# A change to a kernel

A Trainium2 kernel in raw Bass. Each change is traced through the code before it is run; then its result is given, and at the end why.

## The inputs

From the reference program:

~~~python
kernel_name = 'mk_adaln_ffn_d2_seqx_r2_0e5e32'
~~~

The reference program's inputs, by name, type and shape:

~~~text
x: float32 [32, 128, 1024]
itok_B_1_198: int32 [32]
itok_B_0_6: int32 [32]
L0_cond_weights: float32 [200, 128, 128]
L0_ffn_gate_w: float32 [64, 1024]
L0_ffn_wg: float32 [64, 1024, 384]
L0_ffn_wu: float32 [64, 1024, 384]
L0_ffn_wd: float32 [64, 384, 1024]
L1_cond_W: float32 [1024, 1024]
L1_cond_A: float32 [8, 16, 1024]
L1_cond_Bm: float32 [8, 1024, 16]
L1_cond_scalings: float32 [8]
L1_ffn_base_w: float32 [1024, 1024]
L1_ffn_base_b: float32 [1024]
L1_ffn_router_w: float32 [8, 1024]
L1_ffn_router_b: float32 [8]
L1_ffn_lora_A: float32 [8, 1024, 16]
L1_ffn_lora_B: float32 [8, 16, 1024]
~~~

## The kernel

This version passes the check below. Parts that the changes do not touch are left out, as marked.

~~~python
from contextlib import ExitStack
import concourse.bass as bass
from concourse import mybir
F32 = mybir.dt.float32
F32R = mybir.dt.float32r
BF16 = mybir.dt.bfloat16
I32 = mybir.dt.int32
ALU = mybir.AluOpType
ACT = mybir.ActivationFunctionType
AX_X = mybir.AxisListType.X
P = 128
NB = 32
D = 1024
E = 64
I = 384
CAP = 256
TOK = NB * P
NA = 8
R = 16
NX = D + NA + NA * R
CG = [(0, 392), (392, 784), (784, NX)]
MW = NX + 2 * R
XA = [784, NX + R]
ORD = [8, 0, 1, 2, 3, 4, 5, 6, 7]
UN = 1536
NRAW = 4
NHL = 8
NY = 4
# ... lines 29 to 33 left out
class Count:
    def __init__(self, eng, sem):
        self.eng, self.sem, self.n = eng, sem, 0
    def mark(self, ins):
        self.n += 1
        ins.then_inc(self.sem, 1)
        return self.n
    def link(self, ins):
        self.eng.wait_ge(self.sem, self.mark(ins))
def adaln_ffn_kernel(nc, x, cond, adap, w0, gate_w, wg, wu, wd, W, A, Bm, scal,
                     base_w, base_b, router_w, router_b, lora_A, lora_B, out):
# ... lines 45 to 47 left out
    yd = nc.dram_tensor("yd", (TOK + P, D), F32, kind="Internal").ap()
    yd4 = yd.rearrange("t (f s) -> (t f) s", f=4)
    wdr = nc.dram_tensor("wdr", (TOK + P, E), F32, kind="Internal").ap()
    acc = nc.dram_tensor("accd", (TOK + P, D), F32, kind="Internal").ap()
    tab = nc.dram_tensor("tabd", (E * NB + 1, P), F32, kind="Internal").ap()
    tab_v = tab[0:E * NB, :].rearrange("(e i) t -> i e t", i=NB)
    atd = nc.dram_tensor("atd", (NA * P, 2 * P), F32, kind="Internal").ap()
    m8d = nc.dram_tensor("m8d", (3 * P, NX), F32, kind="Internal").ap()
    with ExitStack() as ctx:
        def sb(name, shape, dt, stack=None):
            return (stack or ctx).enter_context(nc.sbuf_tensor(name, shape, dt))
        def sem(name):
            return ctx.enter_context(nc.semaphore(name))
        ps = ctx.enter_context(nc.psum_tensor("ps", [P, 8, 512], F32))
        def bank(b, a=0, z=512, p=P):
            return ps[0:p, b, a:z]
# ... lines 64 to 78 left out
        laR = sb("laR", [P, 8, NA, R], F32)
        bmR = sb("bmR", [P, 8, NA, R], F32)
        moe = ExitStack()
        raw = sb("raw", [P, NRAW, UN], F32, moe)
        rt0 = ExitStack()
        wall = sb("wall", [P, 16, P], F32, rt0)
        yrow = sb("yrow", [P, NY, D], F32, rt0)
        rt0.close()
        hH = sb("hH", [P, 3, CAP], F32R, moe)
        hL = sb("hL", [P, 3, CAP], F32R, moe)
        ot = sb("ot", [P, 2, D], F32, moe)
        Wg = sb("Wg", [P, 2, 2, E], F32, moe)
        tokf = sb("tokf", [P, 4, 2], F32, moe)
        tq = sb("tq", [P, 4, 4, 2], F32, moe)
        idx4 = sb("idx4", [P, 4, 8], I32, moe)
        gu = sb("gu", [P, 2, CAP], F32, moe)
        sil = sb("sil", [P, CAP], F32, moe)
        prod = sb("prod", [P, CAP], F32, moe)
        G = sb("G", [P, 2, 2, P], F32, moe)
        Gj = sb("Gj", [P, 2, P], F32, moe)
        cnt = sb("cnt", [P, 2], F32, moe)
        yts = ExitStack()
        sb("ygap0", [P, UN], F32, yts)
        yTH = sb("yTH", [P, 2, 8, 2 * P], F32R, yts)
# ... lines 103 to 108 stand in the diff
        xt = sb("xt", [P, 4, D], F32, rt)
        gHL = sb("gHL", [P, 8, 2 * E], F32R, rt)
        lgt = sb("lgt", [P, 2, 2 * P], F32, rt)
        eye2 = sb("eye2", [P, E], F32, rt)
        gw = raw[0:E, 0, 0:D]
        gwp = raw[0:E, 1, 0:D]
        zrow = sb("zrow", [P, 256], F32, rt)
        macc = sb("macc", [P, NB + 1, E], BF16, rt)
        mask = sb("mask", [P, 4, E], BF16, rt)
        lgs = sb("lgs", [P, 4, E], F32, rt)
        top8 = sb("m8", [P, 4, 8], F32, rt)
        condi = sb("condi", [P, NB], I32, rt)
        adi = sb("adi", [P, NB], I32, rt)
        cidx = sb("cidx", [P, NB], I32, rt)
# ... lines 123 to 133 left out
        sm = sb("sm", [P, 4], F32, rt)
        rc = sb("rc", [P, 4], F32, rt)
        e32 = sb("e32", [P, 2, E], F32, rt)
        tacc = sb("tacc", [P, 2, E], F32, rt)
        ct = sb("ct", [E, 4, P], F32, rt)
        cb = sb("cb", [P, 8, E], F32, rt)
        wy = sb("wy", [P, NB, E], F32, rt)
        rt.close()
        Xg = sb("Xg", [P, 2, 4, 256], F32, moe)
        XR = sb("XR", [P, 2, 4, 8, 32], F32, moe)
        XX = sb("XX", [P, 2, 8, 2 * CAP], F32R, moe)
        moe.close()
        x1 = sb("x1", [P, 6, D], F32)
        MH = sb("MH", [P, 8, MW], F32R)
        ML = sb("ML", [P, 8, MW], F32R)
# ... lines 149 to 154 stand in the diff
        BL = sb("BL", [P, 8, NX], F32R, pre)
        pre.close()
        ar, lb, arp = x1[:, 4, :], x1[:, 5, :], x1[:, 1, :]
        def xq(t):
            return (bmR if t % 2 else laR)[:, :, :, :].rearrange("p q a r -> p (q a r)")
        def wr(k):
            return x1[:, 2 + k % 2, :].rearrange("p (q d) -> p q d", q=8)
        xT = sb("xT", [P, 8, 8, P], F32R)
        m8 = sb("m8a", [P, 2, NX], F32R)
        lbH = sb("lbH", [P, D], F32R)
        lbL = sb("lbL", [P, D], F32R)
        bias = sb("bias", [P, D], F32)
        rb = sb("rb", [P, NA], F32)
        xas = sb("xas", [P, P], F32)
        xaS = sb("xaS", [P, P], F32R)
        lg2 = sb("lg2", [P, NA], F32)
# ... lines 171 to 175 left out
        e2 = sb("e2", [P, 2, NA], F32)
        g2 = sb("g2", [P, NA], F32)
        sm2 = sb("sm2", [P, 2], F32)
        gate = sb("gate", [P, NA], F32)
# ... lines 180 to 182 left out
        osb = sb("osb", [P, 3, D], F32)
# ... lines 184 to 191 left out
        d_small, d_bc, d_gw, d_la = sem("d_small"), sem("d_bc"), sem("d_gw"), sem("d_la")
# ... lines 193 to 196 left out
        d_ys = [sem(f"d_ys{i}") for i in range(NY)]
# ... lines 198 to 204 left out
        s_pc, s_cst, s_cidx, s_dv, s_zr = sem("s_pc"), sem("s_cst"), sem("s_cidx"), sem("s_dv"), sem("s_zr")
        s_gt, s_gh, s_gl = sem("s_gt"), sem("s_gh"), sem("s_gl")
        s_Y, s_yr, s_yq, s_T, s_yh, s_yl = sem("s_Y"), sem("s_yr"), sem("s_yq"), sem("s_T"), sem("s_yh"), sem("s_yl")
        s_lt, s_lte, s_lg = sem("s_lt"), sem("s_lte"), sem("s_lg")
        s_z, s_e, s_wy, s_mask, s_cum = sem("s_z"), sem("s_e"), sem("s_wy"), sem("s_mask"), sem("s_cum")
        s_cte, s_cb, s_idx = sem("s_cte"), sem("s_cb"), sem("s_idx")
        d_raw = [sem(f"d_raw{i}") for i in range(NRAW)]
        s_H, s_L, s_up, s_dn = sem("s_H"), sem("s_L"), sem("s_up"), sem("s_dn")
        s_tq, s_f, s_c2, s_gs = sem("s_tq"), sem("s_f"), sem("s_c2"), sem("s_gs")
        s_hh, s_hl = sem("s_hh"), sem("s_hl")
        s_x0, s_h0 = sem("s_x0"), sem("s_h0")
        s_sl, s_hp, s_out, s_tok, s_wc = sem("s_sl"), sem("s_hp"), sem("s_out"), sem("s_tok"), sem("s_wc")
        d_g = [sem(f"d_g{i}") for i in range(2)]
        d_xg = [sem(f"d_xg{i}") for i in range(2)]
# ... lines 219 to 225 stand in the diff
        d_ab, d_bi = sem("d_ab"), sem("d_bi")
        d_x1 = [sem(f"d_x1{i}") for i in range(6)]
        d_xq = [sem(f"d_xq{i}") for i in range(2)]
        s_xr, s_arp = sem("s_xr"), sem("s_arp")
        d_o = [sem(f"d_o{i}") for i in range(3)]
        s_at, s_ath, s_atl, s_lbh, s_lbl = sem("s_at"), sem("s_ath"), sem("s_atl"), sem("s_lbh"), sem("s_lbl")
        s_xh, s_xl = sem("s_xh"), sem("s_xl")
        s_xa, s_xat, s_xah, s_xal = sem("s_xa"), sem("s_xat"), sem("s_xah"), sem("s_xal")
        d_at, d_m8, s_xc, s_k8 = sem("d_at"), sem("d_m8"), sem("s_xc"), sem("s_k8")
        d_ga = [sem(f"d_ga{i}") for i in range(2)]
        d_gm = [sem(f"d_gm{i}") for i in range(2)]
        s_mz, s_xz = sem("s_mz"), sem("s_xz")
        s_mm, s_z2, s_e2, s_mg, s_mt, s_mth, s_mtl = [sem(n) for n in ("s_mm", "s_z2", "s_e2", "s_mg", "s_mt", "s_mth", "s_mtl")]
        s_lo, s_fin, s_pb, s_pad = sem("s_lo"), sem("s_fin"), sem("s_pb"), sem("s_pad")
# ... lines 240 to 246 left out
        def unit_src(n):
            k, e = units[n]
            h = 0 if k[1] == "A" else 1
            if k[0] == "d":
                return wd[e].rearrange("(j p) h -> p j h", p=P)[:, :, h * 512:(h + 1) * 512]
            v = (wg if k[0] == "g" else wu)[e].rearrange("(p k) i -> p k i", k=8)
            return v[:, 4 * h:4 * h + 4, :]
        def unit_dst(n):
            j = 3 if units[n][0][0] == "d" else 4
            return raw[:, n % NRAW, :].rearrange("p (j c) -> p j c", j=j)
        def wait_retired(eng, n):
            k, e = units[n]
            if k[0] == "d":
# ... lines 260 to 266 stand in the diff
        @block.sync
        def _(eng):
            def load_t(i):
                eng.dma_start(xt[:, i % 4, :], x_r[i * P:(i + 1) * P, :]).then_inc(d_x[i % 4], 16)
            eng.dma_start(condi[:, :], bcast(cond, NB)).then_inc(d_small, 16)
            load_t(0)
            eng.dma_start(gw, gate_w).then_inc(d_gw, 16)
            load_t(1)
            eng.dma_start(adi[:, :], bcast(adap, NB)).then_inc(d_bc, 16)
            load_t(2)
            for a in range(NA):
                eng.dma_start(scp[R * a:R * a + R, :],
                              scal[a:a + 1].rearrange("(a n) -> a n", a=1).to_broadcast([R, 1])).then_inc(d_bc, 16)
# ... lines 280 to 317 left out
            for n in range(len(units)):
                if n < NRAW:
                    i = NB - NRAW + n
                    eng.wait_ge(d_ys[i % NY], 16 * (i // NY + 1))
# ... lines 322 to 328 left out
                if n >= 8 and n - 8 + FILL < len(rest):
                    fill(n - 8 + FILL)
                if n >= 100 and n % 4 == 0 and n < 100 + 4 * NA:
                    e = (n - 100) // 4
                    with nc.allow_non_contiguous_dma(reason="64-byte rows"):
                        eng.dma_start(laR[:, :, e, :],
                                      lora_A[e].rearrange("(q p) r -> p q r", p=P)).then_inc(d_la, 16)
                        eng.dma_start(bmR[:, :, e, :],
                                      Bm[e].rearrange("(q p) r -> p q r", p=P)).then_inc(d_la, 16)
            def load_w(k):
                with nc.allow_non_contiguous_dma(reason="128-byte runs"):
                    for f in range(4):
                        c = f * 256 + 32 * k
# ... lines 342 to 363 stand in the diff
                eng.wait_ge(s_ml, 1)
                for h in range(3):
                    eng.dma_start(m8d[h * P:(h + 1) * P, :], (ML if h == 1 else MH)[:, 7, 0:NX].bitcast(F32))\
                       .then_inc(d_m8, 16)
            def store_at():
                eng.wait_ge(s_atl, 2)
                for h, T in enumerate((MH, ML)):
                    eng.dma_start(atd[:, h * P:(h + 1) * P].rearrange("(a p) c -> p a c", p=P),
                                  T[:, 6, 0:D].rearrange("p (a c) -> p a c", a=NA).bitcast(F32)).then_inc(d_at, 16)
            store_m8()
            for k in range(2, 8):
                eng.wait_ge(s_wl, k)
                load_w(k)
                if k == 4:
                    store_at()
            def load_x(t):
                eng.dma_start(x1[:, t % 6, :], acc[t * P:(t + 1) * P, :]).then_inc(d_x1[t % 6], 16)
# ... lines 381 to 383 left out
            eng.wait_ge(s_wl, 8)
# ... lines 385 to 394 left out
            eng.wait_ge(s_wl, 9)
            load_x(3)
            eng.wait_ge(s_m, 9)
            eng.dma_start(bias[:, :], bcast(base_b, D)).then_inc(d_bi, 16)
            eng.dma_start(rb[:, :], bcast(router_b, NA)).then_inc(d_bi, 16)
# ... lines 400 to 403 left out
            for t in range(4, NB + 6):
# ... lines 405 to 407 left out
                if t < NB:
                    eng.dma_start(x1[:, t % 6, :], acc[t * P:(t + 1) * P, :]).then_inc(d_x1[t % 6], 16)
# ... lines 410 to 412 left out
            for n, g in enumerate((2, 0, 1)):
                a, z = CG[g][0], min(CG[g][1], D)
# ... lines 415 to 419 left out
        def _(eng):
# ... lines 421 to 424 left out
            eng.affine_select(out=ident[:, :], in_=ident[:, :], compare_op=ALU.not_equal, fill=1.0,
                              base=0, pattern=[[-1, P]], channel_multiplier=1)
            eng.affine_select(out=tri[:, :], in_=tri[:, :], compare_op=ALU.is_ge, fill=0.0,
                              base=0, pattern=[[1, P]], channel_multiplier=-1)
            eng.iota(pf[:, :], [[0, 1]], base=0, channel_multiplier=1, allow_small_or_imprecise_dtypes=True)
            eng.iota(slot[:, :], [[P, 2]], base=0, channel_multiplier=1, allow_small_or_imprecise_dtypes=True)
            eng.iota(dum[:, :], [[0, 1]], base=TOK, channel_multiplier=1, allow_small_or_imprecise_dtypes=True)
            eng.iota(e32[:, :, :], [[0, 2], [NB, E]], base=0, channel_multiplier=0,
# ... lines 433 to 441 left out
            eng.affine_select(out=comp[:, :], in_=comp[:, :], compare_op=ALU.is_ge, fill=0.0,
                              base=-1, pattern=[[-1, P]], channel_multiplier=1)
            eng.iota(srow[:, :], [[1, CAP]], base=0, channel_multiplier=0,
# ... lines 445 to 456 left out
            def gather_rows():
                eng.wait_ge(d_z, 16 * 4)
                for s in range(NY):
                    eng.wait_ge(d_ys[s], 16 * len(range(s, NB, NY)))
# ... lines 461 to 528 left out
            eng.wait_ge(s_m, 9)
# ... lines 530 to 536 left out
            for t in range(NB):
                eng.wait_ge(d_x1[t % 6], 16 * (t // 6 + 1))
                eng.tensor_tensor(x1[:, t % 6, :], x1[:, t % 6, :], bias[:, :], ALU.add).then_inc(s_pb, 1)
# ... lines 540 to 543 left out
        def _(eng):
# ... lines 545 to 558 left out
            def turn(i):
                for f, there in enumerate((s_yr, s_yq)):
# ... lines 561 to 563 left out
                    for q in range(4):
                        k = 4 * f + q
                        mm = eng.transpose(bank(2 + f, q * P, (q + 1) * P), yrow[:, i % NY, k * P:(k + 1) * P],
# ... lines 567 to 653 left out
            def up(e):
                eng.wait_ge(s_vl, 2 * e + 2)
                for b in range(3):
                    n = 3 * e + b
                    if n >= 2:
                        eng.wait_ge(s_gs, n - 1)
# ... lines 660 to 671 left out
                                eng.matmul(bank(out, 0, CAP), wl, xx[:, 0:CAP], start=False, stop=False)
                                mm = eng.matmul(bank(out), wh, xx, start=False, stop=(k == 7))
                    mm.then_inc(s_up, 1)
            def down(e):
                eng.wait_ge(s_L, pos[("dB", e)] + 1)
                for j in range(3):
                    eng.wait_ge(s_hl, 3 * e + j + 1)
                    for o in range(4):
                        c, h = divmod(o, 2)
                        if j == 0 and e:
                            eng.wait_ge(s_out, 4 * (e - 1) + o + 1)
                        s = (pos[("dA" if h == 0 else "dB", e)] + 2) % NHL
                        for m, (X, Wt) in enumerate([(hH, HR), (hL, HR), (hH, LR)]):
                            mm = eng.matmul(bank(4 + o), X[:, j, c * P:(c + 1) * P], Wt[:, s, j * 512:(j + 1) * 512],
# ... lines 686 to 709 stand in the diff
            for e in range(E):
                up(e)
                down(e)
            turn_b(16)
            eng.wait_ge(s_bl, 18)
            for j in range(9):
                eng.wait_ge(s_wl, j + 1)
                if j >= 2:
                    eng.wait_ge(s_ml, j - 1)
                if j == 1:
                    eng.wait_ge(s_out, 4 * E)
                if j == 3:
                    eng.wait_ge(s_arp, 1)
                    for f in range(2):
# ... lines 724 to 728 left out
                for q in range(8):
                    for m, (X, Y) in enumerate([(WH, BH), (WH, BL), (WL, BH)]):
# ... lines 731 to 733 left out
                mm.then_inc(s_m, 1)
# ... lines 735 to 752 left out
            def lora(t, groups=(0, 1, 2)):
# ... lines 754 to 757 left out
                for m, (X, Y) in enumerate([(mgH, lbH), (mgH, lbL), (mgL, lbH)]):
                    for g in groups:
                        a, z = CG[g]
                        z = min(z, D)
# ... lines 762 to 821 left out
        def _(eng):
            def evac_y(i):
                if i >= NY:
                    eng.wait_ge(d_ys[i % NY], 16 * (i // NY))
                    eng.wait_ge(s_T, 2 * (i - NY) + 1)
                eng.wait_ge(s_Y, 2 * i + 1)
                eng.activation(yrow[:, i % NY, 0:512].rearrange("q (f j a) -> q f a j", f=2, j=8),
                               bank(0).rearrange("q (f a j) -> q f a j", f=2, j=8), ACT.Copy).then_inc(s_yr, 1)
            def store_y(i):
                eng.wait_ge(s_yr, i + 1)
                eng.wait_ge(s_yq, i + 1)
                eng.dma_start(yd[i * P:(i + 1) * P, :], yrow[:, i % NY, :]).then_inc(d_ys[i % NY], 16)
            def high_y(i, f):
# ... lines 835 to 838 left out
                eng.activation(yTH[:, p % 2, 4 * f:4 * f + 4, c * P:(c + 1) * P],
                               bank(2 + f).rearrange("p (k t) -> p k t", k=4), ACT.Copy).then_inc(s_yh, 1)
            def evac_l(p):
# ... lines 842 to 844 left out
                eng.activation(lgt[:, p % 2, :], bank(4, 0, 2 * P), ACT.Copy).then_inc(s_lte, 1)
            def copy_l(p):
# ... lines 847 to 851 left out
                eng.activation(lgs[:, b:b + 2, :], bank(5, 0, 2 * E).rearrange("p (c e) -> p c e", c=2), ACT.Copy)\
# ... lines 853 to 856 left out
            def copy_c(i):
# ... lines 858 to 862 left out
                eng.activation(ct[:, i % 4, :], bank(6 + i % 2, 0, P, E), ACT.Copy)
                eng.activation(cb[:, i % 8, :], bank(6 + i % 2, P, P + E), ACT.Copy).then_inc(s_cte, 1)
# ... lines 865 to 867 left out
            def share(i):
                eng.wait_ge(s_rc, i + 1)
                eng.activation(wy[:, i, :], wm[:, i % 4, :], ACT.Copy, scale=rc[:, i % 4:i % 4 + 1]).then_inc(s_wy, 1)
# ... lines 871 to 876 left out
            eng.activation(gHL[:, :, 0:E], bank(4).rearrange("p (k e) -> p k e", k=8), ACT.Copy).then_inc(s_gh, 1)
# ... lines 878 to 900 left out
            def split(k, e):
# ... lines 902 to 905 left out
                eng.activation(HR[:, (n + 2) % NHL, :], raw[:, n % NRAW, :], ACT.Copy).then_inc(s_H, 1)
            def spread(e):
# ... lines 908 to 910 left out
                for q in range(4):
                    eng.activation(tq[0:32, e % 4, q, :], tokf[32 * q:32 * q + 32, e % 4, :], ACT.Copy)\
                       .then_inc(s_tq, 1)
                eng.wait_ge(s_tq, 4 * e)
                for f in range(1, 4):
                    eng.activation(tq[32 * f:32 * f + 32, e % 4, :, :], tq[0:32, e % 4, :, :], ACT.Copy)\
                       .then_inc(s_f, 1)
            def high_0(n):
                eng.wait_ge(s_x0, n + 1)
                c, g = divmod(n, 2)
                eng.activation(XX[:, 0, 4 * g:4 * g + 4, c * P:(c + 1) * P],
                               bank(4 + n).rearrange("p (j t) -> p j t", j=4), ACT.Copy).then_inc(s_h0, 1)
            def high_x(e, c):
# ... lines 924 to 928 left out
                if e >= 2:
                    eng.wait_ge(s_up, 3 * (e - 1))
                eng.activation(XX[:, e % 2, :, c * P:(c + 1) * P].rearrange("p j (q t) -> p q j t", q=4), XR[:, c, :, :, :],
                               ACT.Copy).then_inc(s_vh, 1)
            def copy_2(n):
                eng.wait_ge(s_up, n + 1)
# ... lines 935 to 937 left out
                eng.activation(gu[:, :, :], ps[:, b0:b0 + 2, CAP:2 * CAP], ACT.Copy).then_inc(s_c2, 1)
            def silu(n):
                eng.wait_ge(s_gs, n + 1)
                eng.activation(sil[:, :], gu[:, 0, :], ACT.Silu).then_inc(s_sl, 1)
            def high_h(n):
                e, b = divmod(n, 3)
                eng.wait_ge(s_hp, n + 1)
                if e:
                    eng.wait_ge(s_dn, 4 * e)
                eng.activation(hH[:, b, :], prod[:, :], ACT.Copy).then_inc(s_hh, 1)
            def result(e, c, h):
                if e:
                    eng.wait_ge(d_sc, 32 * e)
                eng.wait_ge(s_wc, e + 1)
# ... lines 952 to 966 stand in the diff
            split("uA", 0)
            for n in range(4):
                high_0(n)
            split("uB", 0)
            for i in range(NB - 4, NB):
                share(i)
            store_w(NB - 1)
            eng.activation(sil[:, 0:1], pf[:, 0:1], ACT.Silu)
            split("dA", 0)
            for e in range(E):
                if 1 <= e < E - 2:
                    spread(e + 2)
                if e >= 1:
# ... lines 980 to 984 left out
                split("dB", e)
                copy_2(3 * e)
                silu(3 * e)
                high_h(3 * e)
                if e + 1 < E:
                    split("gA", e + 1)
                copy_2(3 * e + 1)
                if e == 0:
                    spread(2)
                silu(3 * e + 1)
                high_h(3 * e + 1)
                if e == 0:
                    high_x(1, 0)
# ... lines 998 to 1030 stand in the diff
                b0 = 3 * (j % 2)
                if k == 8:
                    eng.activation(MH[:, 7, 0:784].rearrange("p (g n) -> p g n", g=2), ps[:, b0:b0 + 2, 0:392], ACT.Copy,
                                   scale=scp[:, 0:1])
                    eng.activation(MH[:, 7, 784:NX], bank(b0 + 2, 0, NX - 784), ACT.Copy, scale=scp[:, 0:1])\
                       .then_inc(s_mh, 1)
                    return
                if k == 6:
                    eng.wait_ge(d_at, 32)
                if k == 7:
                    eng.wait_ge(d_m8, 48)
                eng.activation(MH[:, k, 0:784].rearrange("p (g n) -> p g n", g=2), ps[:, b0:b0 + 2, 0:392], ACT.Copy)
                eng.activation(MH[:, k, 784 + R:NX + R], bank(b0 + 2, 0, NX - 784), ACT.Copy).then_inc(s_mh, 1)
            def high_t():
                for f in range(2):
                    eng.wait_ge(s_at, f + 1)
                    eng.activation(MH[:, 6, 0:D].rearrange("p (a k r) -> p k a r", a=NA, k=8)[:, 4 * f:4 * f + 4],
                                   bank(6 + f).rearrange("p (k a r) -> p k a r", k=4, a=NA), ACT.Copy).then_inc(s_ath, 1)
            def high_r(t):
# ... lines 1050 to 1052 left out
                eng.activation(xth(t).rearrange("p j (q t) -> p q j t", q=4), xr(t), ACT.Copy).then_inc(s_xh, 1)
            def copy_a(t):
# ... lines 1055 to 1058 left out
                for h, T in enumerate((MH, ML)):
                    mm = eng.activation(T[:, :, c:c + R],
                                        ats[:, t % 2, h * P:(h + 1) * P].rearrange("p (k r) -> p k r", k=8), ACT.Copy)
                mm.then_inc(s_xc, 1)
            def high_a(t):
                eng.wait_ge(s_xat, t + 1)
                if t:
                    eng.wait_ge(s_k8, t)
                eng.activation(xaS[:, :], bank(6, 0, P), ACT.Copy).then_inc(s_xah, 1)
            def exp2(t):
                eng.wait_ge(s_z2, t + 1)
                if t >= 2:
                    eng.wait_ge(s_mg, t - 1)
                eng.activation(e2[:, t % 2, :], z2[:, 0:NA], ACT.Exp).then_inc(s_e2, 1)
            def high_g(t):
                eng.wait_ge(s_mt, t + 1)
# ... lines 1075 to 1081 stand in the diff
                if j == 8:
                    copy_a(0)
                    high_r(0)
                high_m(j)
                if j + 2 < 9:
                    high_w(j + 2)
                if j == 2:
                    high_t()
            copy_a(1)
            eng.wait_ge(d_ab, 32)
            high_r(1)
            eng.activation(lbH[:, :], lb, ACT.Copy).then_inc(s_lbh, 1)
            for t in range(NB):
                if t:
# ... lines 1096 to 1108 left out
        def _(eng):
# ... lines 1110 to 1127 left out
            eng.tensor_tensor(gHL[:, :, E:2 * E], bank(4).rearrange("p (k e) -> p k e", k=8),
                              gHL[:, :, 0:E].bitcast(F32), ALU.subtract).then_inc(s_gl, 1)
# ... lines 1130 to 1140 left out
            def evac_q(i):
                if i >= NY:
                    eng.wait_ge(d_ys[i % NY], 16 * (i // NY))
                    eng.wait_ge(s_T, 2 * (i - NY) + 2)
                eng.wait_ge(s_Y, 2 * i + 2)
                eng.tensor_copy(yrow[:, i % NY, 512:D].rearrange("q (f j a) -> q f a j", f=2, j=8),
                                bank(1).rearrange("q (f a j) -> q f a j", f=2, j=8)).then_inc(s_yq, 1)
            def low_y(i, f):
# ... lines 1149 to 1151 left out
                eng.tensor_tensor(yTL[a], bank(2 + f).rearrange("p (k t) -> p k t", k=4), yTH[a].bitcast(F32),
                                  ALU.subtract).then_inc(s_yl, 1)
# ... lines 1154 to 1157 left out
            def shift(i):
                eng.wait_ge(s_dv, seen["m", i])
                b = i % 4
                eng.tensor_scalar(zz[:, b, :], lgs[:, b, :], top8[:, b, 0:1], ZMIN, ALU.subtract, ALU.max)\
# ... lines 1162 to 1237 left out
            top(NB - 1)
            choose(NB - 2)
            choose(NB - 1)
            marks(NB - 2)
            marks(NB - 1)
            shift(NB - 2)
            shift(NB - 1)
            def direct_slots():
                eng.wait_ge(s_c0, 1)
                eng.wait_ge(s_cst, 2)
                n = ch.mark(eng.tensor_copy(se[:, :], bank(1, P - 1, P + 1, NB2)))
                eng.tensor_scalar(c0s[:, 0:P], bank(1, 0, P, NB2), float(CAP), None, ALU.min)
                eng.wait_ge(s_dv, n)
                ch.link(eng.tensor_scalar(oh1[:, :], srow[:, :], se[:, 1:2], None, ALU.is_ge))
# ... lines 1252 to 1257 stand in the diff
                    ins = eng.tensor_scalar(Gj[:, c, :], bank(2 + e, a, a + P), slot[:, c:c + 1], None,
                                            ALU.is_le, ALU.add, accum_out=cnt[:, c:c + 1])
                ch.link(ins)
                for c in range(2):
                    a = c * CAP + P
                    ins = eng.tensor_scalar(tokf[:, e, c:c + 1], bank(2 + e, a, a + 1), cnt[:, c:c + 1],
                                            slot[:, 0:1], ALU.add, ALU.min)
                ch.link(ins)
                eng.tensor_scalar(toki[:, :].rearrange("p (c e) -> p c e", c=2)[:, :, e], tokf[:, e, :], float(TOK), None,
                                  ALU.add).then_inc(s_tok, 2)
            def table_rows():
                eng.wait_ge(s_cb, NB)
                eng.tensor_scalar(t128[:, :, :], tacc[:, :, :], float(P), None, ALU.mult)
# ... lines 1271 to 1279 left out
            def split(k, e):
                n = pos[(k, e)]
                eng.wait_ge(s_H, n + 1)
                eng.tensor_tensor(LR[:, (n + 2) % NHL, :], raw[:, n % NRAW, :], HR[:, (n + 2) % NHL, :].bitcast(F32),
                                  ALU.subtract).then_inc(s_L, 1)
            def low_0(n):
# ... lines 1286 to 1288 left out
                mm = eng.tensor_tensor(XX[:, 0, 4 * g:4 * g + 4, lo:lo + P],
                                       bank(4 + n).rearrange("p (j t) -> p j t", j=4),
                                       XX[:, 0, 4 * g:4 * g + 4, hi:hi + P].bitcast(F32), ALU.subtract)
# ... lines 1292 to 1298 left out
            def low_x(e, c):
                eng.wait_ge(s_vh, 2 * (e - 1) + c + 1)
                lo, hi = CAP + c * P, c * P
                eng.tensor_tensor(XX[:, e % 2, :, lo:lo + P].rearrange("p j (q t) -> p q j t", q=4), XR[:, c, :, :, :],
                                  XX[:, e % 2, :, hi:hi + P].rearrange("p j (q t) -> p q j t", q=4).bitcast(F32),
                                  ALU.subtract).then_inc(s_vl, 1)
# ... lines 1305 to 1308 left out
            def join(n):
                b0 = 2 * (n % 2)
                eng.wait_ge(s_c2, n + 1)
                eng.tensor_tensor(gu[:, :, :], ps[:, b0:b0 + 2, 0:CAP], gu[:, :, :], ALU.add).then_inc(s_gs, 1)
# ... lines 1313 to 1317 left out
            def low_h(n):
                eng.wait_ge(s_hh, n + 1)
                eng.tensor_tensor(hL[:, n % 3, :], prod[:, :], hH[:, n % 3, :].bitcast(F32), ALU.subtract)\
                   .then_inc(s_hl, 1)
            def count(e):
                eng.wait_ge(d_g[e % 2], 32 * (e // 2))
                for c in range(2):
                    ins = eng.tensor_scalar(Gj[:, c, :], G[:, e % 2, c, :], slot[:, c:c + 1], None,
                                            ALU.is_le, ALU.add, accum_out=cnt[:, c:c + 1])
                    seen["t", e] = ch.mark(ins)
            def token(e):
                eng.wait_ge(s_dv, seen["t", e])
                for c in range(2):
                    n = ch.mark(eng.tensor_scalar(tokf[:, e % 4, c:c + 1], t128[:, c, e:e + 1], cnt[:, c:c + 1],
                                                  dum[:, 0:1], ALU.add, ALU.min))
                eng.wait_ge(s_dv, n)
                eng.tensor_copy(toki[:, :].rearrange("p (c e) -> p c e", c=2)[:, :, e], tokf[:, e % 4, :])\
                   .then_inc(s_tok, 2)
            def column(e):
# ... lines 1337 to 1342 stand in the diff
            for n in range(4):
                low_0(n)
            split("uA", 0)
            split("uB", 0)
            for i in range(NB - 3, NB):
                tiles(i)
            table_rows()
            for i in range(NB - 4, NB):
                weigh(i)
                invert(i)
            split("dA", 0)
            for e in range(E):
                if 1 <= e < E - 1:
# ... lines 1356 to 1370 left out
                join(3 * e + 1)
                if 1 <= e < E - 3:
                    count(e + 3)
                product(3 * e + 1)
                if 1 <= e < E - 3:
                    token(e + 3)
                low_h(3 * e + 1)
                if e == 0:
                    index(2)
                    for c in range(2):
                        turn_x(1, c)
                    for c in range(2):
                        low_x(1, c)
# ... lines 1384 to 1390 stand in the diff
                    split("gA", 1)
                    split("uA", 1)
                    count(3)
                    token(3)
                    for k in ("gB", "uB", "dA"):
                        split(k, 1)
# ... lines 1397 to 1423 stand in the diff
            def low_m(j):
                k = ORD[j]
                eng.wait_ge(s_mh, j + 1)
                b0 = 3 * (j % 2)
                if k == 8:
                    for g, (a, z) in enumerate(CG):
                        mm = eng.scalar_tensor_tensor(ML[:, 7, a:z], bank(b0 + g, 0, z - a), scp[:, 0:1],
                                                      MH[:, 7, a:z].bitcast(F32), ALU.mult, ALU.subtract)
                    mm.then_inc(s_ml, 1)
                    return
                eng.tensor_tensor(ML[:, k, 0:784].rearrange("p (g n) -> p g n", g=2), ps[:, b0:b0 + 2, 0:392],
                                  MH[:, k, 0:784].rearrange("p (g n) -> p g n", g=2).bitcast(F32), ALU.subtract)
                eng.tensor_tensor(ML[:, k, 784 + R:NX + R], bank(b0 + 2, 0, NX - 784),
                                  MH[:, k, 784 + R:NX + R].bitcast(F32), ALU.subtract).then_inc(s_ml, 1)
# ... lines 1438 to 1443 left out
            def low_t():
                for f in range(2):
                    eng.wait_ge(s_ath, f + 1)
                    a = (slice(None), slice(4 * f, 4 * f + 4))
                    eng.tensor_tensor(ML[:, 6, 0:D].rearrange("p (a k r) -> p k a r", a=NA, k=8)[a],
                                      bank(6 + f).rearrange("p (k a r) -> p k a r", k=4, a=NA),
                                      MH[:, 6, 0:D].rearrange("p (a k r) -> p k a r", a=NA, k=8)[a].bitcast(F32),
                                      ALU.subtract).then_inc(s_atl, 1)
            def low_r(t):
                eng.wait_ge(s_xh, t + 1)
                if t >= 4:
                    eng.wait_ge(s_mm, t - 3)
                eng.tensor_tensor(xtl(t).rearrange("p j (q t) -> p q j t", q=4), xr(t),
# ... lines 1457 to 1463 stand in the diff
                    permute_a()
                if j == 8:
                    turn_r(0)
                    low_r(0)
                low_m(j)
                if j + 2 < 9:
                    low_w(j + 2)
                if j == 2:
                    low_t()
            eng.memset(z2[:, 8:14], 1e30).then_inc(s_pad, 1)
            def copy_3(t):
                eng.wait_ge(s_mm, t + 1)
                if t == 0:
# ... lines 1477 to 1482 left out
            def low_a(t):
                eng.wait_ge(s_xah, t + 1)
                eng.tensor_tensor(xaS[2 * R:3 * R, :], ps[2 * R:3 * R, 6, 0:P], xaS[2 * R:3 * R, :].bitcast(F32),
                                  ALU.subtract).then_inc(s_xal, 1)
            def gate_of(t):
                b2, o = lbank(t) + 2, D - XA[0] + R * (1 - t % 2)
# ... lines 1489 to 1492 left out
                ch.link(eng.tensor_tensor(lg2[:, :], bank(b2, o, o + NA), rb[:, :], ALU.add))
# ... lines 1494 to 1496 left out
                ch.link(eng.tensor_scalar(z2[:, 0:NA], lg2[:, :], mx2[:, 0:1], ZMIN, ALU.subtract, ALU.max))
# ... lines 1498 to 1501 left out
                ch.link(eng.scalar_tensor_tensor(g2[:, :], zr2[:, 0:NA], 0.5, e2[:, t % 2, :], ALU.is_ge, ALU.mult,
# ... lines 1503 to 1507 left out
                eng.tensor_tensor(mg[:, :].rearrange("p (a r) -> p a r", a=NA),
                                  bank(b2, o + NA, o + NA + P).rearrange("p (a r) -> p a r", a=NA),
                                  gate[:, :].unsqueeze(2).to_broadcast([P, NA, R]), ALU.mult).then_inc(s_mg, 1)
            def low_g(t):
                eng.wait_ge(s_mth, t + 1)
                eng.tensor_tensor(mgL[:, :], bank(7, 0, P), mgH[:, :].bitcast(F32), ALU.subtract)\
                   .then_inc(s_mtl, 1)
            def final(t):
# ... lines 1516 to 1520 left out
                eng.tensor_tensor(osb[:, t % 3, 0:784].rearrange("p (g n) -> p g n", g=2), ps[:, b0:b0 + 2, 0:392],
                                  x1[:, s, 0:784].rearrange("p (g n) -> p g n", g=2), ALU.add).then_inc(s_fin, 1)
                eng.tensor_tensor(osb[:, t % 3, 784:D], bank(b0 + 2, o, o + D - 784), x1[:, s, 784:D],
                                  ALU.add).then_inc(s_fin, 1)
            def final_last():
# ... lines 1526 to 1529 left out
                for n, g in enumerate((2, 0, 1)):
                    a, z = CG[g]
                    z = min(z, D)
                    i = o if g == 2 else 0
                    eng.wait_ge(s_lo, t + 1 + n)
                    eng.tensor_tensor(osb[:, t % 3, a:z], bank(b0 + g, i, i + z - a), x1[:, s, a:z], ALU.add)\
# ... lines 1536 to 1539 left out
            eng.tensor_tensor(lbL[:, :], lb, lbH[:, :].bitcast(F32), ALU.subtract).then_inc(s_lbl, 1)
# ... lines 1541 to 1581 left out
~~~

## The check

Each version is built for the chip and then run in the instruction-level simulator with its race detector on. The run must end, and the outputs must be finite and agree with the reference within bounds. A version can fail by a data race, a semaphore race, a deadlock, NaN or inf, wrong values, a read of memory that it has not written, or a refusal by the build. The simulator fills memory that was never written with NaN and refuses most reads of bytes that still belong to an earlier tile.

## Change 1, to the kernel above

~~~diff
--- before.py
+++ after.py
@@ -103,6 +103,10 @@
         sb("ygap1", [P, (NHL - 1) * UN - 4096], F32, yts)
         yTL = sb("yTL", [P, 2, 8, 2 * P], F32R, yts)
         yts.close()
+        xbs = ExitStack()
+        sb("xbgap", [P, 2 * UN], F32, xbs)
+        xbA = sb("xbA", [P, 3, D], F32, xbs)
+        xbs.close()
         HR = sb("HR", [P, NHL, UN], F32R, moe)
         LR = sb("LR", [P, NHL, UN], F32R, moe)
         rt = ExitStack()
@@ -149,6 +153,7 @@
         ats = sb("ats", [P, 2, 2 * P], F32)
         xr0 = sb("xr0", [P, 4, 8, 32], F32)
         pre = ExitStack()
+        sb("wgap", [P, 464], F32, pre)
         WL = sb("WL", [P, 2, 8, P], F32R, pre)
         WH = sb("WH", [P, 2, 8, P], F32R, pre)
         BH = sb("BH", [P, 8, NX], F32R, pre)
@@ -219,7 +224,7 @@
         d_wg = [sem(f"d_wg{i}") for i in range(2)]
         s_vt, s_vh, s_vl, s_i4, s_gwp = sem("s_vt"), sem("s_vh"), sem("s_vl"), sem("s_i4"), sem("s_gwp")
         d_sc = sem("d_sc")
-        d_bw = [sem(f"d_bw{i}") for i in range(5)]
+        d_bw = [sem(f"d_bw{i}") for i in range(4)]
         d_wr = [sem(f"d_wr{i}") for i in range(2)]
         s_bf, s_bh, s_bl, s_wh, s_wl = sem("s_bf"), sem("s_bh"), sem("s_bl"), sem("s_wh"), sem("s_wl")
         s_m, s_mh, s_ml = sem("s_m"), sem("s_mh"), sem("s_ml")
@@ -260,7 +265,11 @@
                 eng.wait_ge(s_dn, 4 * (e + 1))
             else:
                 eng.wait_ge(s_up, 3 * (e + 1))
-        SB = [0, 1, 4, 5]
+        XB = [0, 1, 4, 5, 3]
+        def base(j):
+            return xbA[:, j, :] if j < 3 else x1[:, XB[j - 3], :]
+        def base_group(j):
+            return 0 if j < 3 else 1 if j < 5 else 2
         def bcast(ap1, n):
             return ap1.rearrange("(a n) -> a n", a=1).to_broadcast([P, n])
         block = ctx.enter_context(nc.Block())
@@ -342,22 +351,21 @@
                         eng.dma_start(wr(k)[:, :, 32 * f:32 * f + 32],
                                       W.rearrange("(q p) d -> p q d", p=P)[:, :, c:c + 32]).then_inc(d_wr[k % 2], 16)
             def load_b(j):
-                if j >= 4:
-                    eng.wait_ge(s_bf, 2 * j - 5)
-                eng.dma_start(x1[:, SB[j % 4], :], base_w[j * P:(j + 1) * P, :]).then_inc(d_bw[j % 4], 16)
+                eng.dma_start(base(j), base_w[j * P:(j + 1) * P, :]).then_inc(d_bw[base_group(j)], 16)
+            eng.wait_ge(s_dn, 4 * (E - 1))
+            for j in range(3):
+                load_b(j)
             eng.wait_ge(s_L, len(units) - 2)
-            eng.dma_start(x1[0:NA, 2, :], router_w).then_inc(d_bw[4], 16)
-            load_b(0)
-            load_b(1)
+            eng.dma_start(x1[0:NA, 2, :], router_w).then_inc(d_bw[3], 16)
+            load_b(3)
+            load_b(4)
             eng.wait_ge(s_L, len(units))
-            load_b(2)
-            load_b(3)
-            load_w(1)
+            for j in range(5, 8):
+                load_b(j)
             eng.wait_ge(s_bf, 1)
             load_w(0)
-            for j in range(4, 8):
-                load_b(j)
             eng.wait_ge(s_bf, 17)
+            load_w(1)
             eng.dma_start(ar, A.rearrange("a r d -> (a r) d")).then_inc(d_ab, 16)
             eng.dma_start(lb, lora_B.rearrange("e r d -> (e r) d")).then_inc(d_ab, 16)
             def store_m8():
@@ -686,24 +694,26 @@
                                             start=(j == 0 and m == 0), stop=(j == 2 and m == 2))
                         if j == 2:
                             mm.then_inc(s_dn, 1)
-                        if e == E - 1 and j >= 1:
-                            turn_b(8 * (j - 1) + 2 * o)
-                            turn_b(8 * (j - 1) + 2 * o + 1)
+                        if e == E - 1:
+                            for n in ([o], [4 + 2 * o, 5 + 2 * o], [12 + o])[j]:
+                                turn_b(n)
             def turn_b(n):
+                if n == 2:
+                    eng.wait_ge(s_gs, 3 * E)
                 if n == 0:
-                    eng.wait_ge(d_bw[4], 16)
-                    eng.wait_ge(s_gs, 3 * E)
+                    eng.wait_ge(d_bw[3], 16)
+                    eng.wait_ge(s_gs, 3 * E - 1)
                     for q in range(8):
-                        mm = eng.transpose(bank(0, q * NA, (q + 1) * NA), x1[0:NA, 2, q * P:(q + 1) * P],
+                        mm = eng.transpose(bank(2, q * NA, (q + 1) * NA), x1[0:NA, 2, q * P:(q + 1) * P],
                                            ident[0:NA, 0:NA])
                 else:
                     j, f = divmod(n - 1, 2)
-                    eng.wait_ge(d_bw[j % 4], 16 * (j // 4 + 1))
+                    eng.wait_ge(d_bw[base_group(j)], 16 * (3, 2, 3)[base_group(j)])
                     if n >= 4:
                         eng.wait_ge(s_bl, n - 2)
                     for r in range(4):
                         q = 4 * f + r
-                        mm = eng.transpose(bank(n % 4, r * P, (r + 1) * P), x1[:, SB[j % 4], q * P:(q + 1) * P],
+                        mm = eng.transpose(bank((n + 2) % 4, r * P, (r + 1) * P), base(j)[:, q * P:(q + 1) * P],
                                            ident[:, :])
                 mm.then_inc(s_bf, 1)
             turn_0()
@@ -952,15 +962,25 @@
                 eng.wait_ge(s_dn, 4 * e + 2 * c + h + 1)
                 eng.activation(ot[:, c, h * 512:(h + 1) * 512], bank(4 + 2 * c + h), ACT.Copy,
                                scale=wcol[:, c * E + e:c * E + e + 1]).then_inc(s_out, 1)
+            def high_w(j):
+                k = ORD[j]
+                if k < 8:
+                    eng.wait_ge(d_wr[k % 2], 64 * (k // 2 + 1))
+                    src = wr(k)
+                else:
+                    src = bmR[:, :, :, :].rearrange("p q a r -> p q (a r)")
+                if j >= 2:
+                    eng.wait_ge(s_m, j - 1)
+                eng.activation(WH[:, j % 2, :, :], src, ACT.Copy).then_inc(s_wh, 1)
             def high_b(n):
                 eng.wait_ge(s_bf, n + 1)
                 if n == 0:
-                    eng.activation(BH[:, :, D:D + NA], bank(0, 0, 64).rearrange("p (q a) -> p q a", q=8), ACT.Copy)\
+                    eng.activation(BH[:, :, D:D + NA], bank(2, 0, 64).rearrange("p (q a) -> p q a", q=8), ACT.Copy)\
                        .then_inc(s_bh, 1)
                 else:
                     j, f = divmod(n - 1, 2)
                     eng.activation(BH[:, 4 * f:4 * f + 4, j * P:(j + 1) * P],
-                                   bank(n % 4).rearrange("p (q n) -> p q n", q=4), ACT.Copy).then_inc(s_bh, 1)
+                                   bank((n + 2) % 4).rearrange("p (q n) -> p q n", q=4), ACT.Copy).then_inc(s_bh, 1)
             split("gA", 0)
             split("gB", 0)
             spread(1)
@@ -998,33 +1018,26 @@
                     high_x(1, 1)
                 if e + 1 < E:
                     split("uA", e + 1)
+                else:
+                    eng.wait_ge(s_dn, 4 * (E - 1))
+                    eng.wait_ge(d_la, 16 * 16)
+                    high_w(0)
                 copy_2(3 * e + 2)
+                if e == E - 1:
+                    eng.activation(BH[:, :, D + NA:NX], laR[:, :, :, :].rearrange("p q a r -> p q (a r)"), ACT.Copy)\
+                       .then_inc(s_bh, 1)
                 silu(3 * e + 2)
                 high_h(3 * e + 2)
                 if e + 1 < E:
                     for k in ("gB", "uB", "dA"):
                         split(k, e + 1)
-            eng.wait_ge(d_la, 16 * 16)
-            eng.activation(BH[:, :, D + NA:NX], laR[:, :, :, :].rearrange("p q a r -> p q (a r)"), ACT.Copy)\
-               .then_inc(s_bh, 1)
-            for n in range(8):
+            for n in range(12):
                 high_b(n)
             for o in range(4):
                 result(E - 1, o // 2, o % 2)
-                high_b(8 + 2 * o)
-                high_b(9 + 2 * o)
+                high_b(12 + o)
             high_b(16)
             eng.wait_ge(s_dn, 4 * E)
-            def high_w(j):
-                k = ORD[j]
-                if k < 8:
-                    eng.wait_ge(d_wr[k % 2], 64 * (k // 2 + 1))
-                    src = wr(k)
-                else:
-                    src = bmR[:, :, :, :].rearrange("p q a r -> p q (a r)")
-                if j >= 2:
-                    eng.wait_ge(s_m, j - 1)
-                eng.activation(WH[:, j % 2, :, :], src, ACT.Copy).then_inc(s_wh, 1)
             def high_m(j):
                 k = ORD[j]
                 eng.wait_ge(s_m, j + 1)
@@ -1075,7 +1088,6 @@
                 if t:
                     eng.wait_ge(s_lo, t)
                 eng.activation(mgH[:, :], bank(7, 0, P), ACT.Copy).then_inc(s_mth, 1)
-            high_w(0)
             high_w(1)
             eng.wait_ge(d_sc, 32 * E)
             for j in range(9):
@@ -1252,6 +1264,9 @@
                 eng.scalar_tensor_tensor(oh[:, :], srow[:, :], se[:, 0:1], oh1[:, :], ALU.is_lt, ALU.mult)\
                    .then_inc(s_oh, 1)
             def direct_token(e):
+                if e == 0:
+                    for s in range(NY):
+                        eng.wait_ge(d_ys[s], 16 * (NB // NY))
                 eng.wait_ge(s_g0, e + 1)
                 for c in range(2):
                     a = c * CAP
@@ -1337,6 +1352,12 @@
                 eng.wait_ge(d_wg[e % 2], 32 * (e // 2 + 1))
                 eng.tensor_copy(wcol[:, :].rearrange("p (c e) -> p c e", c=2)[:, :, e], Wg[:, e % 2, :, e])\
                    .then_inc(s_wc, 1)
+            def low_w(j):
+                k = ORD[j]
+                eng.wait_ge(s_wh, j + 1)
+                src = wr(k) if k < 8 else bmR[:, :, :, :].rearrange("p q a r -> p q (a r)")
+                eng.tensor_tensor(WL[:, j % 2, :, :], src, WH[:, j % 2, :, :].bitcast(F32), ALU.subtract)\
+                   .then_inc(s_wl, 1)
             split("gA", 0)
             split("gB", 0)
             index(1)
@@ -1384,7 +1405,14 @@
                         column(c)
                 elif e + 1 < E:
                     split("gA", e + 1)
+                else:
+                    low_w(0)
                 join(3 * e + 2)
+                if e == E - 1:
+                    eng.wait_ge(s_up, 3 * E)
+                    eng.wait_ge(s_bh, 1)
+                    eng.tensor_tensor(BL[:, :, D + NA:NX], laR[:, :, :, :].rearrange("p q a r -> p q (a r)"),
+                                      BH[:, :, D + NA:NX].bitcast(F32), ALU.subtract).then_inc(s_bl, 1)
                 product(3 * e + 2)
                 low_h(3 * e + 2)
                 if e == 0:
@@ -1397,27 +1425,17 @@
                 elif e + 1 < E:
                     for k in ("uA", "gB", "uB", "dA"):
                         split(k, e + 1)
-            eng.wait_ge(s_up, 3 * E)
-            eng.wait_ge(s_bh, 1)
-            eng.tensor_tensor(BL[:, :, D + NA:NX], laR[:, :, :, :].rearrange("p q a r -> p q (a r)"),
-                              BH[:, :, D + NA:NX].bitcast(F32), ALU.subtract).then_inc(s_bl, 1)
             for n in range(17):
                 eng.wait_ge(s_bh, n + 2)
                 if n == 0:
-                    ins = eng.tensor_tensor(BL[:, :, D:D + NA], bank(0, 0, 64).rearrange("p (q a) -> p q a", q=8),
+                    ins = eng.tensor_tensor(BL[:, :, D:D + NA], bank(2, 0, 64).rearrange("p (q a) -> p q a", q=8),
                                             BH[:, :, D:D + NA].bitcast(F32), ALU.subtract)
                 else:
                     j, f = divmod(n - 1, 2)
                     a = (slice(None), slice(4 * f, 4 * f + 4), slice(j * P, (j + 1) * P))
-                    ins = eng.tensor_tensor(BL[a], bank(n % 4).rearrange("p (q n) -> p q n", q=4),
+                    ins = eng.tensor_tensor(BL[a], bank((n + 2) % 4).rearrange("p (q n) -> p q n", q=4),
                                             BH[a].bitcast(F32), ALU.subtract)
                 ins.then_inc(s_bl, 1)
-            def low_w(j):
-                k = ORD[j]
-                eng.wait_ge(s_wh, j + 1)
-                src = wr(k) if k < 8 else bmR[:, :, :, :].rearrange("p q a r -> p q (a r)")
-                eng.tensor_tensor(WL[:, j % 2, :, :], src, WH[:, j % 2, :, :].bitcast(F32), ALU.subtract)\
-                   .then_inc(s_wl, 1)
             def turn_r(t):
                 eng.wait_ge(d_xq[t % 2], 64 * (t // 2 + 1))
                 eng.transpose(xr(t).rearrange("p q j t -> p (q j t)"), xq(t)).then_inc(s_xr, 1)
@@ -1457,7 +1475,6 @@
                                   xth(t).rearrange("p j (q t) -> p q j t", q=4).bitcast(F32),
                                   ALU.subtract).then_inc(s_xl, 1)
             eng.wait_ge(s_dn, 4 * E)
-            low_w(0)
             low_w(1)
             for j in range(9):
                 if j == 1:
~~~

### Trace

1. The diff, in order.
 - xbA `[P,3,D]` is carved behind `xbgap` (2*UN floats), at the addresses HR takes afterwards.
 - wgap (464 floats) goes before WL, WH, BH, BL.
 - d_bw shrinks from 5 semaphores to 4.
 - SB is replaced by XB, base(j), base_group(j).
 - Sync: base rows 0-2 load after s_dn 4(E-1), rows 3-4 after s_L len-2, rows 5-7 after s_L len. load_w(1) moves behind s_bf 17.
 - PE: turn_b is spread over j = 0, 1, 2. n = 0 goes to bank 2, others to bank (n+2)%4. The wait before n = 0 becomes s_gs 3E-1, with s_gs 3E before n = 2.
 - ScalarE: high_w(0) and the laR part of BH move into e = E-1. high_b banks follow, 12 first and then 4.
 - VectorE: low_w(0) and the BL part move into e = E-1. Banks follow. direct_token(0) gains d_ys waits.

2. Does xbA hit live HR slots? A slot is 1536*4 = 6144 bytes. The gap is 12288 bytes, so xbA covers slots 2 and 3. From e = 1 the splits run gA, uA, gB, uB, dA, dB, so e = 63 has units 378..383, and (n+2)%8 gives 4,5,6,7,0,1. Slots 2 and 3 hold dA and dB of e = 62. These are last read by down(62), which also waits for their s_L. `eng.wait_ge(s_dn, 4 * (E - 1))` = 252 covers all four increments of down(62). Ordered.

3. x1 lies on raw: both are 24576 bytes. Units 380 and 381 use raw slots 0 and 1, bytes 0..12287, which are x1 rows 0, 1, 2. s_L >= 382 frees them for router_w (row 2), base 3 (row 0) and base 4 (row 1). s_L >= 384 frees rows 3, 4, 5 for base 5, 6, 7 in rows 4, 5, 3. load_w(0) overwrites row 2 after s_bf 1. load_w(1) overwrites row 3, that is base 7, after s_bf 17. ar and lb take rows 4 and 5 behind the same wait. No overlap remains.

4. d_bw counts: group 0 gets 3 DMAs (48), group 1 gets 2 (32), group 2 gets 3 (48), group 3 gets 1 (16). `16 * (3, 2, 3)[base_group(j)]` waits for each full total. The Trainium skill's DMA page warns that a partial count on a shared semaphore proves nothing; here only full totals are waited for, and that suffices.

5. Early WH[0] and WL[0]. Relative to raw, hH to cnt end at 47400 (47424 if rounded to 32). LR starts at 96576, so slot 2 starts at 108864 and slot 4 at 121152. MH, ML, ats and xr0 end at 107008, and wgap's 1856 bytes bring WL to 108864. WL[0] is inside LR slot 2; WH[0] is 117056..121151, the end of slot 3. Both are free at s_dn 252, which ScalarE waits for, and VectorE follows through s_wh. With that rounding the fit is exact; the allocator's rounding itself is not printed.

6. The BH piece starts at or after 125248, over LR slots 4-7, Xg and XR. It follows copy_2(191), which waits s_up 192. BL is over XX and waits s_up 192 itself. s_bh: laR gives 1, high_b(n) gives n+2, matching `eng.wait_ge(s_bh, n + 2)`. bmR and laR are complete at d_la 256 = 8 experts * 2 * 16. Closed.

7. turn_b order: j = 0 issues 0,1,2,3; j = 1 issues 4..11; j = 2 issues 12..15; then 16. s_bf is in order. For n >= 4 bank (n+2)%4 was last used by n-4. s_bl n-2 means the laR part plus entries 0..n-4, so its subtraction is done. The reuse among transposes holds.

8. Which PSUM banks do the last up products use? join(n) has `b0 = 2 * (n % 2)` and reads `ps[:, b0:b0 + 2, 0:CAP]`. For e = 63: n = 189 uses banks 2,3; n = 190 uses 0,1; n = 191 uses 2,3. join(n) raises s_gs to n+1. up's own `eng.wait_ge(s_gs, n - 1)` agrees: n = 191 waits 190, which is join(189), the former user of 2,3.

9. Now turn_b(0): `eng.wait_ge(s_gs, 3 * E - 1)` is s_gs >= 191, so join(190) is done and banks 0,1 are free. The transposes write `bank(2, q * NA, (q + 1) * NA)`, bank 2. That bank holds the up result of n = 191, still to be read by join(191), columns 0..255, and by copy_2(191), columns 256..511. turn_b(1) goes to bank (1+2)%4 = 3, all 512 columns. The wait for 192, which would protect banks 2,3, stands only at n = 2, whose target is bank 0.

10. Does another wait order PE behind join(191)? down(63) at j = 0 waits s_hl 190, the low_h of product 189; s_L 384 concerns weights. turn_b(0) waits d_bw[3], loaded after s_L 382 and s_dn 252. turn_b(1) waits d_bw[0] 48, loaded after s_dn 252. None needs join(191) or copy_2(191). On ScalarE, high_w(0) even stands before copy_2(191), and on VectorE low_w(0) stands before join(191), so the reads come later still. s_out 4(e-1)+o+1 concerns banks 4-7 of the previous expert. Nothing closes the gap.

11. Effect: PE writes race with ScalarE and VectorE reads of bank 2 and 3, on every partition of the transposes. The Trainium skill's PSUM page says accesses of two engines to one bank and quadrant must be guarded by semaphore. If the write lands first, gate and up of expert 63's last block are replaced as well.

12. A second place: xT starts at 107008 while WL moved by 1856 bytes, so xT's 4096-byte slots no longer line up with WL/WH. At j == 8 high_r(0) writes xth(0) while PE may read WL[0] and WH[0]. The definition of xth and the waits of high_r are left out, so this is not counted.

13. direct_token's added d_ys waits are 16*8 on each of four semaphores, reached by store_y's 32 stores; they fit the existing totals. No cycle appears: s_dn 252 needs only work issued before it.

14. Weighing: loads, slots and counts hold, but the bank choice and the s_gs threshold in turn_b are mismatched, leaving the transposes into banks 2 and 3 unordered with the last join and copy_2. The race is present by the semaphores on every schedule; wrong values would be its consequence. The forecast is a data race in PSUM.

Verdict before the run: it fails with a data race (chance of passing: 4 in 100).

### Result

The version failed with a data race.

~~~text
PsumBankConflict: PSUM bank conflict (core 0): Activation READ(ps) and the earlier PE WRITE(ps) both use PSUM bank 2, partitions 0-31, and nothing orders them: the earlier instruction is PE instruction #9218 and engine Activation is only synchronized with PE instructions through #9207.
Prior Instruction I-15626 :  PE Matmult out=[dt.float32@ps_set+1080:[[4096, 128], [1, 8]]] in=[dt.float32@ident_set:[[128, 8], [1, 8]], dt.float32@x1_set+2944:[[6144, 8], [1, 128]]] start_tensor_calc=True stop_tensor_calc=True is_transpose=True tile_size=(32, 128) tile_position=(0, 0)  update:S[s_bf]++1
Current Instruction I-25010 : ACT Activation wait:S[s_hp]>=191 out=[dt.float32@gu_set:[[512, 128], [1, 512]]] in=[dt.float32@ps_set+1280:[[4096, 128], [512, 2], [1, 256]], 0, 1, 0] func=ActivationFunctionType.Copy  update:S[s_c2]++1
~~~

## Trying a fix

Step 9: PE #9218 is `turn_b(0)` in bank 2; the ACT read at +1280 is `copy_2(191)`. The changed bank numbers mismatch the waits; 0, 1, 2, 3 match them. Step 12's overlap also needs `high_r(0)` behind `s_m` 9: no 4096-byte xT slot avoids live bytes.

~~~diff
--- before.py
+++ after.py
@@ -705,5 +705,5 @@
                     eng.wait_ge(s_gs, 3 * E - 1)
                     for q in range(8):
-                        mm = eng.transpose(bank(2, q * NA, (q + 1) * NA), x1[0:NA, 2, q * P:(q + 1) * P],
+                        mm = eng.transpose(bank(0, q * NA, (q + 1) * NA), x1[0:NA, 2, q * P:(q + 1) * P],
                                            ident[0:NA, 0:NA])
                 else:
@@ -714,5 +714,5 @@
                     for r in range(4):
                         q = 4 * f + r
-                        mm = eng.transpose(bank((n + 2) % 4, r * P, (r + 1) * P), base(j)[:, q * P:(q + 1) * P],
+                        mm = eng.transpose(bank(n % 4, r * P, (r + 1) * P), base(j)[:, q * P:(q + 1) * P],
                                            ident[:, :])
                 mm.then_inc(s_bf, 1)
@@ -976,10 +976,10 @@
                 eng.wait_ge(s_bf, n + 1)
                 if n == 0:
-                    eng.activation(BH[:, :, D:D + NA], bank(2, 0, 64).rearrange("p (q a) -> p q a", q=8), ACT.Copy)\
+                    eng.activation(BH[:, :, D:D + NA], bank(0, 0, 64).rearrange("p (q a) -> p q a", q=8), ACT.Copy)\
                        .then_inc(s_bh, 1)
                 else:
                     j, f = divmod(n - 1, 2)
                     eng.activation(BH[:, 4 * f:4 * f + 4, j * P:(j + 1) * P],
-                                   bank((n + 2) % 4).rearrange("p (q n) -> p q n", q=4), ACT.Copy).then_inc(s_bh, 1)
+                                   bank(n % 4).rearrange("p (q n) -> p q n", q=4), ACT.Copy).then_inc(s_bh, 1)
             split("gA", 0)
             split("gB", 0)
@@ -1094,4 +1094,5 @@
                 if j == 8:
                     copy_a(0)
+                    eng.wait_ge(s_m, 9)
                     high_r(0)
                 high_m(j)
@@ -1429,10 +1430,10 @@
                 eng.wait_ge(s_bh, n + 2)
                 if n == 0:
-                    ins = eng.tensor_tensor(BL[:, :, D:D + NA], bank(2, 0, 64).rearrange("p (q a) -> p q a", q=8),
+                    ins = eng.tensor_tensor(BL[:, :, D:D + NA], bank(0, 0, 64).rearrange("p (q a) -> p q a", q=8),
                                             BH[:, :, D:D + NA].bitcast(F32), ALU.subtract)
                 else:
                     j, f = divmod(n - 1, 2)
                     a = (slice(None), slice(4 * f, 4 * f + 4), slice(j * P, (j + 1) * P))
-                    ins = eng.tensor_tensor(BL[a], bank((n + 2) % 4).rearrange("p (q n) -> p q n", q=4),
+                    ins = eng.tensor_tensor(BL[a], bank(n % 4).rearrange("p (q n) -> p q n", q=4),
                                             BH[a].bitcast(F32), ALU.subtract)
                 ins.then_inc(s_bl, 1)
~~~

Entries 0 and 1 now take banks 0 and 1, free at `s_gs` 191; entries 2 and 3 take banks 2 and 3 behind 192. Reuse remains four entries apart. The new `s_m` wait keeps `high_r(0)`, and `low_r(0)` through `s_xh`, behind every read of WH, WL and BH; PE likely needs neither to finish j = 8. The remaining risk lies in the left-out tile definitions, the allocator's rounding and the left-out waits around moved buffers. Chance of passing: 80 in 100.

The patched version passed the check.

The run bears out the bank renumbering: entries 0 and 1 now follow readers covered by `s_gs` 191. That cures the PSUM race at its source; the patched version was not run on a chip. The added `eng.wait_ge(s_m, 9)` was not tested alone. "Step 12's overlap also needs" it is a guess: the slot of `xth(0)` and the waits of `high_r` are left out. The offset between xT and WL does not rest on the assumed rounding: both are placed right after xr0, and wgap's 1856 bytes are a multiple of 32. It gives up any overlap of `high_r(0)` with the j = 8 matmuls.

## Why change 1 failed

The rule that decides the case is that two engines on one PSUM bank and quadrant must be ordered, as the Trainium skill's PSUM page says. A threshold on `s_gs` frees only the banks whose last reader it counts.

Before the change, `turn_b(0)` itself waited `eng.wait_ge(s_gs, 3 * E)`, so every transpose followed the last join, and through it the last copy.

By that page an overlap on the chip raises a collision error and gives wrong reads. An early transpose would also overwrite values still to be read.

The trace in hindsight. The forecast was right, by the real cause. Steps 8 to 10 decided it.

Step 6 is false in "over LR slots 4-7, Xg and XR": BH has 37120 bytes, from 125248 to 162367, and XX starts at 162112 by step 5's rounding, so BH also covers 256 bytes of `XX[:, 0]`. That is harmless: `up(62)` was its last reader, and ScalarE has waited s_dn 252.

Step 5 rested on guessed rounding. Step 12 left the shifted xT open, on left-out lines. The runs do not settle it: the failing run stopped at the PSUM conflict, and the patched version carries both the bank change and the added wait.

To carry over. When a change moves PSUM writes to other banks, or lowers the wait in front of them, check that some chain of waits orders each write behind the last readers of the bank it now uses. Where banks alternate by trip, take the last readers by trip number and bank parity.
